# A change to a kernel

A Trainium2 kernel in raw Bass. Each change is traced through the code before it is run; then its result is given, and at the end why.

## The reference

~~~python
import numpy as np
import jax
import jax.numpy as jnp
def _softmax(x, axis=-1):
    return jax.nn.softmax(x, axis=axis)
def _gelu(x):
    return jax.nn.gelu(x, approximate=True)
def _silu(x):
    return jax.nn.silu(x)
def _sigmoid(x):
    return jax.nn.sigmoid(x)
def _layernorm(x, axis=-1, eps=1e-05):
    m = jnp.mean(x, axis=axis, keepdims=True)
    v = jnp.var(x, axis=axis, keepdims=True)
    return (x - m) / jnp.sqrt(v + eps)
def _scatter_add(tgt, idx, src, axis=0):
    return tgt.at[idx].add(src)
def _segment_sum(src, seg, n):
    return jax.ops.segment_sum(src, seg, n)
kernel_name = 'mk_rec_standalone_d1_rec_r8_9c95ec'
def setup_inputs(seed: int=0):
    np.random.seed(seed)
    _w = jnp.asarray
    def _rec_inputs():
        import jax
        import jax.numpy as jnp
        _rk = jax.random.key(seed)
        r_keys = -0.0002422 + 0.999987 * jax.random.normal(jax.random.fold_in(_rk, 1), (2048, 200, 64), jnp.float32)
        r_queries = -0.00356592 + 0.997978 * jax.random.normal(jax.random.fold_in(_rk, 2), (2048, 1, 64), jnp.float32)
        r_mask = jax.random.randint(jax.random.fold_in(_rk, 3), (2048, 200), 0, 2, jnp.int32)
        return (r_keys, r_queries, r_mask)
    r_keys, r_queries, r_mask = _rec_inputs()
    def _L0_rec_setup():
        import jax, jax.numpy as jnp
        import numpy as np
        EPS = 1e-08
        def dice(x, alpha, gamma, beta):
            mean = jnp.mean(x, axis=(0, 1))
            var = jnp.var(x, axis=(0, 1))
            xn = (x - mean) * jax.lax.rsqrt(var + EPS) * gamma + beta
            p = jax.nn.sigmoid(xn)
            return p * x + (1.0 - p) * alpha * x
        key = jax.random.key(seed)
        ks = jax.random.split(key, 8)
        B, L, E = (256, 200, 64)
        H1, H2 = (80, 40)
        inp = {'keys': jax.random.normal(ks[0], (B, L, E), dtype=jnp.float32), 'queries': jax.random.normal(ks[1], (B, 1, E), dtype=jnp.float32), 'mask': jax.random.randint(ks[2], (B, L), 0, 2, dtype=jnp.int32), 'W1': jax.random.normal(ks[3], (4 * E, H1), dtype=jnp.float32) / np.sqrt(4 * E), 'b1': jnp.zeros((H1,), dtype=jnp.float32), 'alpha1': jnp.zeros((H1,), dtype=jnp.float32), 'g1': jnp.ones((H1,), dtype=jnp.float32), 'be1': jnp.zeros((H1,), dtype=jnp.float32), 'W2': jax.random.normal(ks[4], (H1, H2), dtype=jnp.float32) / np.sqrt(H1), 'b2': jnp.zeros((H2,), dtype=jnp.float32), 'alpha2': jnp.zeros((H2,), dtype=jnp.float32), 'g2': jnp.ones((H2,), dtype=jnp.float32), 'be2': jnp.zeros((H2,), dtype=jnp.float32), 'W3': jax.random.normal(ks[5], (H2, 1), dtype=jnp.float32) / np.sqrt(H2), 'b3': jnp.zeros((1,), dtype=jnp.float32), 'alpha3': jnp.zeros((1,), dtype=jnp.float32), 'g3': jnp.ones((1,), dtype=jnp.float32), 'be3': jnp.zeros((1,), dtype=jnp.float32)}
        return inp
    _L0_rec_all = _L0_rec_setup()
    _L0_rec_in = {k: v for k, v in _L0_rec_all.items() if k in ('W1', 'b1', 'alpha1', 'g1', 'be1', 'W2', 'b2', 'alpha2', 'g2', 'be2', 'W3', 'b3', 'alpha3', 'g3', 'be3')}
    del _L0_rec_all
    return {'r_keys': r_keys, 'r_queries': r_queries, 'r_mask': r_mask, 'L0_rec_W1': _L0_rec_in['W1'], 'L0_rec_b1': _L0_rec_in['b1'], 'L0_rec_alpha1': _L0_rec_in['alpha1'], 'L0_rec_g1': _L0_rec_in['g1'], 'L0_rec_be1': _L0_rec_in['be1'], 'L0_rec_W2': _L0_rec_in['W2'], 'L0_rec_b2': _L0_rec_in['b2'], 'L0_rec_alpha2': _L0_rec_in['alpha2'], 'L0_rec_g2': _L0_rec_in['g2'], 'L0_rec_be2': _L0_rec_in['be2'], 'L0_rec_W3': _L0_rec_in['W3'], 'L0_rec_b3': _L0_rec_in['b3'], 'L0_rec_alpha3': _L0_rec_in['alpha3'], 'L0_rec_g3': _L0_rec_in['g3'], 'L0_rec_be3': _L0_rec_in['be3']}
def reference(r_keys, r_queries, r_mask, L0_rec_W1, L0_rec_b1, L0_rec_alpha1, L0_rec_g1, L0_rec_be1, L0_rec_W2, L0_rec_b2, L0_rec_alpha2, L0_rec_g2, L0_rec_be2, L0_rec_W3, L0_rec_b3, L0_rec_alpha3, L0_rec_g3, L0_rec_be3):
    import jax
    import jax.numpy as jnp
    def _L0_rec_ref(keys, queries, mask, W1, b1, alpha1, g1, be1, W2, b2, alpha2, g2, be2, W3, b3, alpha3, g3, be3):
        import jax, jax.numpy as jnp
        import numpy as np
        EPS = 1e-08
        def dice(x, alpha, gamma, beta):
            mean = jnp.mean(x, axis=(0, 1))
            var = jnp.var(x, axis=(0, 1))
            xn = (x - mean) * jax.lax.rsqrt(var + EPS) * gamma + beta
            p = jax.nn.sigmoid(xn)
            return p * x + (1.0 - p) * alpha * x
        B, L, E = keys.shape
        q = jnp.broadcast_to(queries, (B, L, E))
        att_in = jnp.concatenate([q, keys, q - keys, q * keys], axis=-1)
        h = dice(att_in @ W1 + b1, alpha1, g1, be1)
        h = dice(h @ W2 + b2, alpha2, g2, be2)
        s = dice(h @ W3 + b3, alpha3, g3, be3)
        score = jnp.swapaxes(s, 1, 2)
        m = (1 - mask)[:, None, :].astype(score.dtype)
        out = jnp.matmul(score * m, keys)
        return out
    y = _L0_rec_ref(r_keys, r_queries, r_mask, L0_rec_W1, L0_rec_b1, L0_rec_alpha1, L0_rec_g1, L0_rec_be1, L0_rec_W2, L0_rec_b2, L0_rec_alpha2, L0_rec_g2, L0_rec_be2, L0_rec_W3, L0_rec_b3, L0_rec_alpha3, L0_rec_g3, L0_rec_be3)
    return y
_drawn_inputs = setup_inputs
def setup_inputs(seed=0):
    import zlib
    import numpy as np
    out = dict(_drawn_inputs(seed))
    spreads = {'L0_rec_b1': (0.0, 0.1),
     'L0_rec_alpha1': (0.0, 0.1),
     'L0_rec_g1': (1.0, 0.2),
     'L0_rec_be1': (0.0, 0.1),
     'L0_rec_b2': (0.0, 0.1),
     'L0_rec_alpha2': (0.0, 0.1),
     'L0_rec_g2': (1.0, 0.2),
     'L0_rec_be2': (0.0, 0.372)}
    factors = {}
    for name, (base, spread) in spreads.items():
        noise = np.random.default_rng([zlib.crc32(name.encode()), seed]).standard_normal(out[name].shape)
        drawn = base * np.exp(spread * noise) if base else spread * noise
        out[name] = jnp.asarray(drawn.astype(out[name].dtype))
    for name, factor in factors.items():
        out[name] = (out[name] * factor).astype(out[name].dtype)
    return out
~~~

## The kernel

This version passes the check below. Parts that the changes do not touch are left out, as marked.

~~~python
from contextlib import ExitStack
import concourse.bass as bass
from concourse import mybir
F32 = mybir.dt.float32
I32 = mybir.dt.int32
ALU = mybir.AluOpType
ACT = mybir.ActivationFunctionType
P = 128
BATCHES, TOKENS, E = 2048, 200, 64
H1, H2 = 80, 40
EPS = 1e-8
TINY = 2.0 ** -40
BANK = 512
GROUPS = BATCHES // 8
COLS = 4 * TOKENS
RING = 4
# ... lines 17 to 22 stand in the diff
TILES_C = GROUPS // 2
FULL = 16
FULLS = TILES_C // FULL
RING_C = 4
# ... lines 27 to 51 stand in the diff
            return ctx.enter_context(nc.sbuf_tensor(name, shape, dt))
        def sem(name):
            return ctx.enter_context(nc.semaphore(name))
        def sems(name, n):
            return [sem(f"{name}{r}") for r in range(n)]
        psum = ctx.enter_context(nc.psum_tensor("psum", [P, 8, BANK], F32))
        con = sb("con", [P, K_COLS])
        par = sb("par", [P, Q_COLS])
        w1s = sb("w1s", [P, 4, H1])
        wA = sb("wA", [P, H1])
        wArest = sb("wArest", [P, 2 * REST])
# ... lines 63 to 77 stand in the diff
        def cutter(arena):
            at = [0]
            def cut(n):
                at[0] += n
                return arena[:, at[0] - n:at[0]]
            return cut
        cut = cutter(arena_ad)
# ... lines 85 to 88 left out
        qT = cut(GROUPS * 4)
        cMain = cut(GROUPS * 4)
# ... lines 91 to 100 stand in the diff
        x2c = cut(RING_Y * 2 * COLS).rearrange("p (r g n) -> p r g n", r=RING_Y, g=2)
        s3 = cut(n_x3)
        maskI = s3.bitcast(I32)
        x3 = cut(n_x3)
        maskF = cut(n_x3)
        p2 = cut(RING_C * 2 * COLS).rearrange("p (r n) -> p r n", r=RING_C)
        st2 = p2.rearrange("p r n -> p (r n)")[:, 0:12 * GROUPS]
        cut = cutter(arena_bc)
        sT = cut(2 * (BATCHES + 32)).rearrange("p (c n) -> p c n", c=2)
        sU = cut(RING_D * 2 * 64).rearrange("p (r c n) -> p r c n", r=RING_D, c=2)
        oD = arena_bc[:, RING_Y * 2 * COLS + n_x3:][:, 0:2 * RING_D * BANK].rearrange(
            "p (s u n) -> p s u n", s=2, u=RING_D)
        st3 = sb("st3", [P, 6 * FULLS])
        const_loaded = sem("const_loaded")
# ... lines 115 to 122 stand in the diff
        out_stored = sems("out_stored", 2)
        small = sem("small")
        setup_done = sem("setup_done")
        c_ready = sem("c_ready")
        wM_built = sems("wM_built", RING)
        wM_scaled = sems("wM_scaled", RING)
        x1_done = sems("x1_done", RING)
        main_out = sems("main_out", 2)
        rest_out = sems("rest_out", 2)
        st_main_done = sems("st_main_done", RING)
        st_rest_done = sems("st_rest_done", 2)
        stat_in = sem("stat_in")
        stat_sum = sem("stat_sum")
        root_in = sem("root_in")
# ... lines 137 to 144 stand in the diff
        p2_ready = sems("p2_ready", RING_C)
        h2_ready = sems("h2_ready", RING_Y)
        y2_ready = sems("y2_ready", RING_Y)
        pool_c = sem("pool_c")
        mask_ready = sem("mask_ready")
# ... lines 150 to 155 stand in the diff
        sT_out = sems("sT_out", 2)
        sU_ready = sems("sU_ready", RING_D)
        o_done = sems("o_done", RING_D)
        o_out = sems("o_out", RING_D)
        def wait_reuse(eng, s, n):
            if not (isinstance(n, int) and n == 0):
                eng.wait_ge(s, n)
        block = ctx.enter_context(nc.Block())
        @block.sync
        def _(sp):
# ... lines 166 to 190 left out
            for r in range(RING):
                store_x1(BLOCKS - 1, r)
            for r in range(RING):
# ... lines 194 to 239 stand in the diff
            def load_x2(F, t):
                q = t % RING_Y
                if not (isinstance(F, int) and t < RING_Y):
                    use = (FULL // RING_Y) * F + t // RING_Y
                    sp.wait_ge(h2_ready[q], use)
# ... lines 245 to 284 left out
        def _(pool):
            pool.wait_ge(setup_done, 1)
            def add_wB(i, r):
                pool.wait_ge(wM_scaled[r], i + 1)
                pool.tensor_tensor(wM[:, r, :, :], wM[:, r, :, :],
                                   wB[:, :].unsqueeze(1).broadcast_to([P, 4, MCOLS]),
                                   ALU.add).then_inc(wM_built[r], 1)
# ... lines 292 to 309 stand in the diff
                    y = p2[0:2 * H2, q, CUT_C:]
                    pool.tensor_tensor(y, y, beta2, ALU.add).then_inc(pool_c, 1)
# ... lines 312 to 322 stand in the diff
            half = GROUPS * 2
            for n in range(2):
                for h in range(2):
                    rows = slice(64 * h, 64 * h + 64)
# ... lines 327 to 334 left out
            def x1_group(i, r):
# ... lines 336 to 345 left out
                for j in range(4):
                    last = pe.matmul(psum[32 * j:32 * j + 32, 4 + b, s * TOKENS:(s + 1) * TOKENS],
                                     wM[:, r, j, 2 * MAIN:MCOLS], keysA[:, r, j * TOKENS:(j + 1) * TOKENS],
                                     start=True, stop=True)
                last.then_inc(x1_done[r], 1)
            for r in range(RING):
                x1_group(0, r)
# ... lines 353 to 396 stand in the diff
                wait_reuse(pe, x3_out, F)
                for t in range(FULL):
# ... lines 399 to 401 left out
                    for g in range(2):
                        for a in range(2):
# ... lines 404 to 407 left out
                            last = pe.matmul(psum[32 * ct:32 * ct + 32, 0, 0:2 * TOKENS],
                                             w3z[0:2 * H2, 30 - 2 * t:62 - 2 * t],
                                             p2[0:2 * H2, q, c:c + 2 * TOKENS],
                                             start=(t == 0), stop=(t == FULL - 1))
                    last.then_inc(x3_done[q], 1)
# ... lines 413 to 420 stand in the diff
                    pe.wait_ge(sT_out[0], n)
                    pe.wait_ge(sT_out[1], n - 1)
# ... lines 423 to 429 left out
            def unit_sums(i, r):
# ... lines 431 to 437 left out
                last.then_inc(o_done[r], 1)
            for r in range(RING_D):
                unit_sums(0, r)
            with pe.Fori(1, UNITS // RING_D) as i:
                for r in range(RING_D):
# ... lines 443 to 451 stand in the diff
                for j in range(4):
                    last = act.activation(wM[:, r, j, :], wD[:, :], ACT.Identity, bias=0.0,
                                          scale=qT[:, bass.ds(4 * RING * i + 4 * r + j, 1)])
                last.then_inc(wM_scaled[r], 1)
# ... lines 456 to 458 left out
                for r in range(RING):
                    scale_wD(i, r)
# ... lines 461 to 491 stand in the diff
                    q = t % RING_C
                    act.wait_ge(x2c_loaded[t % RING_Y], 16 * ((FULL // RING_Y) * F + (t // RING_Y + 1)))
# ... lines 494 to 500 stand in the diff
                sigmoid2(F)
            root(3)
            act.wait_ge(dice_ready, 3)
# ... lines 504 to 510 stand in the diff
                act.wait_ge(sT_done, n + 1)
                act.copy(sT[0:m, 1, 2 * P * n:2 * P * (n + 1)], psum[0:m, 1 + 2 * (n % 2), 0:2 * P]
                         ).then_inc(sT_out[1], 1)
            act.wait_ge(sT_out[0], FULLS + 1)
            act.wait_ge(sT_out[1], FULLS)
# ... lines 516 to 527 left out
        def _(v):
            steps = [0]
            def link(ins):
                steps[0] += 1
                ins.then_inc(small, 1)
                v.wait_ge(small, steps[0])
# ... lines 534 to 540 stand in the diff
                rows, main, at = slice(64 * h, 64 * h + 64), MAIN * h, REST * h
                link(v.tensor_copy(wArest[rows, at:at + REST], wA[rows, MAIN:H1]))
                for a, b, n in ((main, 0, MAIN), (2 * MAIN + at, MAIN, REST)):
# ... lines 544 to 550 stand in the diff
            link(v.tensor_scalar(cRest, psum[:, 2, 0:GROUPS], par[:, Q_B1B:Q_B1B + 1], None, ALU.add))
            assert steps[0] == SMALL_C
# ... lines 553 to 558 left out
            def block_a(i):
# ... lines 560 to 580 left out
                for b in range(2):
                    v.wait_ge(rest_out[b], i + 1)
                    v.bn_stats(stRest[:, bass.ds(12 * i + 6 * b, 6)], xRest[:, b, :]
                               ).then_inc(st_rest_done[b], 1)
# ... lines 585 to 647 stand in the diff
                if r >= 3:
                    stats_x2(0, r - 3)
# ... lines 650 to 652 left out
                    stats_x2(i if r >= 3 else i - 1, (r - 3) % RING_X)
            for r in (RING_X - 3, RING_X - 2, RING_X - 1):
# ... lines 655 to 704 stand in the diff
            for n in range(FULLS):
# ... lines 706 to 708 left out
            def sums_out(i2, s):
                for r in range(RING_D):
# ... lines 711 to 724 stand in the diff
    from concourse.bass_utils import run_bass_kernel_spmd as run
# ... lines 726 to 733 left out
    keysU = np.ascontiguousarray(
        keys.reshape(*order, TOKENS, E).transpose(0, 5, 2, 4, 1, 3, 6, 7)
        .reshape(UNITS, 4, 8, TOKENS, E).transpose(0, 3, 1, 2, 4)).reshape(UNITS, TOKENS, 4, BANK)
# ... lines 737 to 766 stand in the diff
                    ("w1", w["W1"]), ("params", par), ("consts", con)):
        arrays[name] = np.ascontiguousarray(x)
        args.append(nc.dram_tensor(name, x.shape, mybir.dt.from_np(x.dtype), kind="ExternalInput").ap())
    args.append(nc.dram_tensor("x1_main", (GROUPS, P, COLS), F32, kind="Internal").ap())
    args.append(nc.dram_tensor("x1_rest", (GROUPS // 2, P, 2 * TOKENS), F32, kind="Internal").ap())
    args.append(nc.dram_tensor("x2_dram", (GROUPS, 2 * H2, COLS), F32, kind="Internal").ap())
# ... lines 773 to 777 left out
~~~

## The check

Each version is built for the chip and then run in the instruction-level simulator with its race detector on. The run must end, and the outputs must be finite and agree with the reference within bounds. A version can fail by a data race, a semaphore race, a deadlock, NaN or inf, wrong values, a read of memory that it has not written, or a refusal by the build. The simulator fills memory that was never written with NaN and refuses most reads of bytes that still belong to an earlier tile.

## Change 1, to the kernel above

~~~diff
--- before.py
+++ after.py
@@ -17,6 +17,7 @@
 BLOCKS = GROUPS // RING
 RING_X = 8
 BLOCKS_X = GROUPS // RING_X
+PAIRS = RING_X // 2
 MAIN = 64
 REST = H1 - MAIN
 MCOLS = 2 * H1
@@ -27,25 +28,25 @@
 RING_Y = 8
 UNITS = BATCHES // 32
 RING_D = 4
-POOL_B = 400
 POOL_C = 240
-CUT_B = COLS - POOL_B
 CUT_C = 2 * COLS - POOL_C
 X3_HALF = FULLS * TOKENS
 CHUNKS = (96, 104)
 CH = max(CHUNKS)
+T_A, T_SPREAD, T_VAR, T_ROOT, T_INV, T_NONE = range(4, 16, 2)
 K_ID = 0
 K_GA = K_ID + P
 K_GB = K_GA + P
-K_SA = K_GB + P
-K_SB = K_SA + H1
-K_G2 = K_SB + H1
-K_S2 = K_G2 + P
-K_G3 = K_S2 + 2 * H2
-K_COLS = K_G3 + P
-(Q_B1A, Q_B1B, Q_G1, Q_BE1, Q_AL1, Q_B2, Q_G2, Q_BE2, Q_AL2, Q_W3A, Q_W3B, Q_B3, Q_G3, Q_BE3,
- Q_AL3, Q_W2) = range(16)
-Q_COLS = Q_W2 + H2
+K_G2 = K_GB + P
+K_G3 = K_G2 + P
+K_SEL = K_G3 + P
+K_COLS = K_SEL + 8
+Q_G, Q_BE, Q_AL = 0, 4, 8
+Q_B1A, Q_B1B, Q_B2, Q_B3, Q_W3A, Q_W3B = range(12, 18)
+Q_W2A = 18
+Q_W2B = Q_W2A + H2
+Q_COLS = Q_W2B + H2
+DICE = {1: slice(0, 2), 2: slice(2, 3), 3: slice(3, 4)}
 def mask_dice_attention(nc, keysT, keysU, queriesT, mask, w1, params, consts, x1_main, x1_rest, x2_dram, out):
     with ExitStack() as ctx:
         def sb(name, shape, dt=F32):
@@ -63,15 +64,16 @@
         wB = sb("wB", [P, MCOLS])
         wD = sb("wD", [P, MCOLS])
         tmp = sb("tmp", [P, 16])
-        w2d = sb("w2d", [P, 64])
-        w2a = sb("w2a", [P, 64])
+        w2m = sb("w2m", [P, 2 * H2])
+        w2r = sb("w2r", [P, 4, 2 * H2])
         w3z = sb("w3z", [P, 62])
-        sc1 = sb("sc1", [P, 4])
-        sc2 = sb("sc2", [P, 4])
-        sc3 = sb("sc3", [P, 4])
+        scale = sb("scale", [P, 4])
+        bias = sb("bias", [P, 4])
+        beta = sb("beta", [P, 4])
+        dd = sb("dd", [P, 4])
         n_x3 = FULLS * 2 * TOKENS
         n_ad = max(RING * (COLS + 4 * MCOLS + COLS) + 2 * 2 * TOKENS + 2 * (GROUPS * 4) + GROUPS,
-                   RING_X * 2 * COLS, RING_D * 2 * 4 * BANK)
+                   RING_D * 2 * 4 * BANK)
         n_bc = (RING_Y + RING_C) * 2 * COLS + 3 * n_x3
         arena_ad = sb("arena_ad", [P, n_ad])
         arena_bc = sb("arena_bc", [P, n_bc])
@@ -91,10 +93,12 @@
         cRest = cut(GROUPS)
         cut = cutter(arena_ad)
         keysD = cut(RING_D * 2 * 4 * BANK).rearrange("p (r c t n) -> p r c t n", r=RING_D, c=2, t=4)
-        x1 = cutter(arena_ad)(RING_X * 2 * COLS).rearrange("p (r n) -> p r n", r=RING_X)
         cut = cutter(arena_bc)
-        h1 = cut(RING * 2 * COLS).rearrange("p (r n) -> p r n", r=RING)
+        h1 = cut(RING * COLS).rearrange("p (r n) -> p r n", r=RING)
+        h1r = cut(2 * 2 * TOKENS).rearrange("p (r n) -> p r n", r=2)
         x2 = cut(RING_X * COLS).rearrange("p (r n) -> p r n", r=RING_X)
+        x1 = cut(RING_X * COLS).rearrange("p (r n) -> p r n", r=RING_X)
+        x1r = cut(PAIRS * 2 * TOKENS).rearrange("p (r n) -> p r n", r=PAIRS)
         stMain = cut(6 * 2 * GROUPS)
         stRest = cut(6 * GROUPS // 2)
         cut = cutter(arena_bc)
@@ -115,8 +119,9 @@
         keysA_loaded = sems("keysA_loaded", RING)
         x1main_stored = sems("x1main_stored", RING)
         x1rest_stored = sems("x1rest_stored", 2)
-        x1_loaded = sems("x1_loaded", RING_X)
-        x2_stored = sems("x2_stored", RING_X // 2)
+        x1_loaded = sems("x1_loaded", PAIRS)
+        x1r_loaded = sems("x1r_loaded", PAIRS)
+        x2_stored = sems("x2_stored", PAIRS)
         x2c_loaded = sems("x2c_loaded", RING_Y)
         mask_loaded = sem("mask_loaded")
         keysD_loaded = sems("keysD_loaded", RING_D)
@@ -137,8 +142,10 @@
         root_out = sem("root_out")
         dice_ready = sem("dice_ready")
         p1_ready = sems("p1_ready", RING)
-        h1_ready = sems("h1_ready", RING_X)
-        y1_ready = sems("y1_ready", RING_X)
+        p1r_ready = sems("p1r_ready", 2)
+        h1_ready = sems("h1_ready", RING)
+        h1r_ready = sems("h1r_ready", 2)
+        pool_b = sem("pool_b")
         x2_done = sems("x2_done", RING)
         x2_out = sems("x2_out", RING)
         st2_done = sems("st2_done", RING)
@@ -150,6 +157,7 @@
         xm_ready = sem("xm_ready")
         x3_done = sems("x3_done", RING_C)
         x3_out = sem("x3_out")
+        st3_done = sem("st3_done")
         p3_ready = sem("p3_ready")
         s_ready = sem("s_ready")
         sT_done = sem("sT_done")
@@ -194,46 +202,36 @@
                 sp.wait_ge(x1main_stored[r], 16 * BLOCKS)
             for b in range(2):
                 sp.wait_ge(x1rest_stored[b], 16 * BLOCKS)
-            for r in range(RING):
-                sp.wait_ge(st_main_done[r], BLOCKS)
-            for b in range(2):
-                sp.wait_ge(st_rest_done[b], BLOCKS)
-            def load_x1(i, r):
-                sp.dma_start(x1[0:MAIN, r, :].rearrange("c (h n) -> c h n", h=2),
-                             x1_main[bass.ds(RING_X * i + r, 1), :, :]
-                             .rearrange("a (h c) n -> (a c) h n", h=2)).then_inc(x1_loaded[r], 16)
-                g = r % 2
-                rest = x1_rest[bass.ds(RING_X // 2 * i + r // 2, 1), :, g * TOKENS:(g + 1) * TOKENS]
-                for h in range(2):
-                    sp.dma_start(x1[MAIN:H1, r, h * COLS:(h + 1) * COLS].rearrange("c (j t) -> c j t", j=4),
-                                 rest.rearrange("a (j h c) t -> h (a c) j t", j=4, h=2)[h]
-                                 ).then_inc(x1_loaded[r], 16)
-            def store_x2(i, r):
-                for g in (r - 1, r):
-                    sp.wait_ge(x2_out[g % RING], 2 * i + (r // RING + 1))
-                for h in range(2):
-                    sp.dma_start(x2_dram[bass.ds(RING_X * i + r - 1, 2), h * H2:(h + 1) * H2, :]
-                                 .rearrange("g c n -> c g n"),
-                                 x2[64 * h:64 * h + H2, r - 1:r + 1, :]).then_inc(x2_stored[r // 2], 16)
+            def load_x1(i, b):
+                sp.dma_start(x1[:, 2 * b:2 * b + 2, :],
+                             x1_main[bass.ds(RING_X * i + 2 * b, 2), :, :].rearrange("g p n -> p g n")
+                             ).then_inc(x1_loaded[b], 16)
+                sp.dma_start(x1r[:, b, :], x1_rest[bass.ds(PAIRS * i + b, 1), :, :].rearrange("a p n -> (a p) n")
+                             ).then_inc(x1r_loaded[b], 16)
+            def store_x2(i, b):
+                for r in (2 * b, 2 * b + 1):
+                    sp.wait_ge(x2_out[r % RING], 2 * i + (r // RING + 1))
+                sp.dma_start(x2_dram[bass.ds(RING_X * i + 2 * b, 2), :, :].rearrange("g c n -> c g n"),
+                             x2[0:2 * H2, 2 * b:2 * b + 2, :]).then_inc(x2_stored[b], 16)
             def blocks_b(i, first):
-                for r in range(RING_X):
-                    sp.wait_ge(x2_done[r % RING], 2 * (i - 1) + (r // RING + 1))
-                    load_x1(i, r)
-                    if r == 1:
-                        if not first:
-                            store_x2(i - 2, RING_X - 1)
-                    elif r % 2:
-                        store_x2(i - 1, r - 2)
-            for r in range(RING_X):
-                load_x1(0, r)
+                for b in range(PAIRS):
+                    for r in (2 * b, 2 * b + 1):
+                        sp.wait_ge(x2_done[r % RING], 2 * (i - 1) + (r // RING + 1))
+                    load_x1(i, b)
+                    if b:
+                        store_x2(i - 1, b - 1)
+                    elif not first:
+                        store_x2(i - 2, PAIRS - 1)
+            for b in range(PAIRS):
+                load_x1(0, b)
             blocks_b(1, True)
             with sp.Fori(2, BLOCKS_X) as i:
                 blocks_b(i, False)
-            store_x2(BLOCKS_X - 2, RING_X - 1)
-            for r in range(1, RING_X, 2):
-                store_x2(BLOCKS_X - 1, r)
-            for b in range(RING_X // 2):
-                sp.wait_ge(x2_stored[b], 32 * BLOCKS_X)
+            store_x2(BLOCKS_X - 2, PAIRS - 1)
+            for b in range(PAIRS):
+                store_x2(BLOCKS_X - 1, b)
+            for b in range(PAIRS):
+                sp.wait_ge(x2_stored[b], 16 * BLOCKS_X)
             for r in range(RING):
                 sp.wait_ge(st2_done[r], BLOCKS)
             sp.dma_start(maskI, mask).then_inc(mask_loaded, 16)
@@ -292,18 +290,24 @@
             with pool.Fori(0, BLOCKS) as i:
                 for r in range(RING):
                     add_wB(i, r)
-            def gate1_pool(i, r):
-                pool.wait_ge(p1_ready[r % RING], 2 * i + (r // RING + 1))
-                y = h1[0:H1, r % RING, :].rearrange("p (h n) -> p h n", h=2)[:, :, CUT_B:]
-                pool.tensor_tensor(y, y, x1[0:H1, r, :].rearrange("p (h n) -> p h n", h=2)[:, :, CUT_B:],
-                                   ALU.mult).then_inc(y1_ready[r], 1)
+            beta1r = beta[:, 1:2].broadcast_to([P, 2 * TOKENS])
+            def gate1_rest(i, b):
+                y = h1r[:, b % 2, :]
+                pool.wait_ge(p1r_ready[b % 2], 2 * i + (b // 2 + 1))
+                pool.tensor_tensor(y, y, beta1r, ALU.add).then_inc(pool_b, 1)
+                pool.wait_ge(pool_b, PAIRS * i + (b + 1))
+                pool.tensor_tensor(y, y, x1r[:, b, :], ALU.mult).then_inc(h1r_ready[b % 2], 1)
             with pool.Fori(0, BLOCKS_X) as i:
-                for r in range(RING_X):
-                    gate1_pool(i, r)
-            beta2 = sc2[0:2 * H2, 2:3].broadcast_to([2 * H2, POOL_C])
+                for b in range(PAIRS):
+                    gate1_rest(i, b)
+            beta2 = beta[0:2 * H2, 2:3].broadcast_to([2 * H2, POOL_C])
             pool.wait_ge(mask_loaded, 16)
             pool.tensor_scalar(maskF, maskI, -1.0, 1.0, ALU.mult, ALU.add).then_inc(mask_ready, 1)
-            with pool.Fori(0, FULLS) as F:
+            def unmask(F):
+                n = bass.ds(2 * TOKENS * F, 2 * TOKENS)
+                pool.wait_ge(x3_out, F + 1)
+                pool.tensor_tensor(maskF[:, n], maskF[:, n], x3[:, n], ALU.mult).then_inc(xm_ready, 1)
+            def gate2_pool(F):
                 for t in range(FULL):
                     q = t % RING_C
                     pool.wait_ge(p2_ready[q], (FULL // RING_C) * F + (t // RING_C + 1))
@@ -312,11 +316,13 @@
                     pool.wait_ge(pool_c, FULL * F + (t + 1))
                     pool.tensor_tensor(y, y, x2c[0:2 * H2, t % RING_Y, 1, CUT_C - COLS:], ALU.mult
                                        ).then_inc(y2_ready[t % RING_Y], 1)
-            pool.wait_ge(x3_out, FULLS)
+                    if t == FULL // 2 and not (isinstance(F, int) and F == 0):
+                        unmask(F - 1)
+            gate2_pool(0)
             pool.wait_ge(mask_ready, 1)
-            for n in range(2):
-                pool.tensor_tensor(maskF[:, n * X3_HALF:(n + 1) * X3_HALF], maskF[:, n * X3_HALF:(n + 1) * X3_HALF],
-                                   x3[:, n * X3_HALF:(n + 1) * X3_HALF], ALU.mult).then_inc(xm_ready, 1)
+            with pool.Fori(1, FULLS) as F:
+                gate2_pool(F)
+            unmask(FULLS - 1)
         @block.tensor
         def _(pe):
             pe.wait_ge(setup_done, 1)
@@ -353,44 +359,41 @@
             with pe.Fori(1, BLOCKS) as i:
                 for r in range(RING):
                     x1_group(i, r)
-            def averages(step, outs):
+            def averages(step, rows, terms):
                 pe.wait_ge(stat_in, step)
-                for col, terms in outs:
-                    for n, (k, m, v) in enumerate(terms):
-                        last = pe.matmul(psum[0:m, 6, col:col + 1], con[:, k:k + m], tmp[:, v:v + 1],
-                                         start=(n == 0), stop=(n == len(terms) - 1))
+                for at, k, v in terms:
+                    last = pe.matmul(psum[0:rows, 6, at:at + 1], con[0:rows, k:k + rows], tmp[0:rows, v:v + 1],
+                                     start=True, stop=True)
                 last.then_inc(stat_sum, 1)
             def warm_up():
                 for _ in range(4):
                     pe.matmul(psum[:, 7, :], con[:, 0:P], con[:, 0:BANK], start=True, stop=True)
-            averages(1, [(0, [(K_GA, P, 0)]), (3, [(K_GB, P, 2)])])
-            averages(2, [(1, [(K_SA, H1, 0), (K_SB, H1, 2)]), (2, [(K_SA, H1, 4), (K_SB, H1, 6)])])
+            averages(1, P, [(0, K_GA, 0), (1, K_GB, 2)])
+            averages(2, P, [(2, K_GA, T_SPREAD), (3, K_GB, T_SPREAD + 1)])
             warm_up()
             pe.wait_ge(dice_ready, 1)
             def x2_group(i, r):
-                q = r % RING
+                q, b = r % RING, (r // 2) % 2
                 wait_reuse(pe, x2_out[q], 2 * i + r // RING)
-                pe.wait_ge(h1_ready[r], i + 1)
-                x = (h1[0:H1, q, :], x1[0:H1, r, :])
+                pe.wait_ge(h1_ready[q], 2 * i + (r // RING + 1))
                 for a in range(2):
-                    if a == 1:
-                        pe.wait_ge(y1_ready[r], i + 1)
-                    for h in range(2):
-                        c = h * COLS + a * (COLS // 2)
-                        pe.matmul(psum[64 * h:64 * h + 64, 2 * q + a, 0:COLS // 2], w2d[0:H1, :],
-                                  x[0][:, c:c + COLS // 2], start=True, stop=(a == 0))
-                for h in range(2):
-                    last = pe.matmul(psum[64 * h:64 * h + 64, 2 * q + 1, COLS // 2 - POOL_B:COLS // 2],
-                                     w2a[0:H1, :], x[1][:, h * COLS + CUT_B:(h + 1) * COLS],
-                                     start=False, stop=True)
+                    pe.matmul(psum[0:2 * H2, 2 * q + a, 0:2 * TOKENS], w2m[:, :],
+                              h1[:, q, a * 2 * TOKENS:(a + 1) * 2 * TOKENS], start=True, stop=False)
+                if r % 2 == 0:
+                    pe.wait_ge(h1r_ready[b], 2 * i + (r // RING + 1))
+                for j in range(4):
+                    c = (j % 2) * TOKENS
+                    last = pe.matmul(psum[0:2 * H2, 2 * q + j // 2, c:c + TOKENS], w2r[:, j, :],
+                                     h1r[:, b, (r % 2) * TOKENS:(r % 2 + 1) * TOKENS],
+                                     start=False, stop=(j % 2 == 1))
                 last.then_inc(x2_done[q], 1)
             for r in range(RING_X):
                 x2_group(0, r)
             with pe.Fori(1, BLOCKS_X) as i:
                 for r in range(RING_X):
                     x2_group(i, r)
-            averages(3, [(0, [(K_G2, P, 0)])])
-            averages(4, [(1, [(K_S2, 2 * H2, 0)]), (2, [(K_S2, 2 * H2, 4)])])
+            averages(3, 2 * H2, [(0, K_G2, 0)])
+            averages(4, 2 * H2, [(2, K_G2, T_SPREAD)])
             warm_up()
             pe.wait_ge(dice_ready, 2)
             def x3_full(F):
@@ -413,8 +416,8 @@
             x3_full(0)
             with pe.Fori(1, FULLS) as F:
                 x3_full(F)
-            averages(5, [(0, [(K_G3, P, 0)])])
-            averages(6, [(1, [(K_G3, P, 4)])])
+            averages(5, P, [(0, K_G3, 0)])
+            averages(6, P, [(2, K_G3, T_SPREAD)])
             for n in range(FULLS):
                 pe.wait_ge(s_ready, n + 1)
                 if n >= 2:
@@ -443,9 +446,11 @@
                     unit_sums(i, r)
         @block.scalar
         def _(act):
-            def root(n):
+            def root(n, rows=P):
+                w = DICE[n].stop - DICE[n].start
                 act.wait_ge(root_in, n)
-                act.activation(tmp[:, 9:10], tmp[:, 8:9], ACT.Sqrt).then_inc(root_out, 1)
+                act.activation(tmp[0:rows, T_ROOT:T_ROOT + w], tmp[0:rows, T_VAR:T_VAR + w], ACT.Sqrt
+                               ).then_inc(root_out, 1)
             def scale_wD(i, r):
                 wait_reuse(act, x1_done[r], i)
                 act.wait_ge(setup_done, 1)
@@ -461,31 +466,39 @@
             root(1)
             act.wait_ge(dice_ready, 1)
             def sigmoid1(i, r):
-                q = r % RING
-                act.wait_ge(x1_loaded[r], 48 * i + 48)
+                q, b = r % RING, r // 2
+                if r % 2 == 0:
+                    act.wait_ge(x1r_loaded[b], 16 * i + 16)
+                    wait_reuse(act, x2_done[(2 * b + 1) % RING], 2 * i + b // 2)
+                    act.activation(h1r[:, b % 2, :], x1r[:, b, :], ACT.Sigmoid, bias=bias[:, 1:2],
+                                   scale=scale[:, 1:2]).then_inc(p1r_ready[b % 2], 1)
+                    act.wait_ge(x1_loaded[b], 16 * i + 16)
                 wait_reuse(act, x2_done[q], 2 * i + r // RING)
-                act.activation(h1[0:H1, q, :], x1[0:H1, r, :], ACT.Sigmoid, bias=sc1[0:H1, 1:2],
-                               scale=sc1[0:H1, 0:1]).then_inc(p1_ready[q], 1)
+                act.activation(h1[:, q, :], x1[:, r, :], ACT.Sigmoid, bias=bias[:, 0:1],
+                               scale=scale[:, 0:1]).then_inc(p1_ready[q], 1)
             def x2_from_psum(i, r):
                 q, use = r % RING, 2 * i + r // RING
                 act.wait_ge(x2_done[q], use + 1)
-                wait_reuse(act, x2_stored[r // 2], 32 * i)
+                wait_reuse(act, x2_stored[r // 2], 16 * i)
                 if not (isinstance(i, int) and i == 0):
                     act.wait_ge(st2_done[q], 2 * (i - 1) + (r // RING + 1))
-                act.activation(x2[:, r, :].rearrange("p (a n) -> p a n", a=2),
-                               psum[:, 2 * q:2 * q + 2, 0:COLS // 2], ACT.Identity,
-                               bias=par[:, Q_B2:Q_B2 + 1]).then_inc(x2_out[q], 1)
-            for r in range(RING_X):
-                sigmoid1(0, r)
-                if r >= 2:
-                    x2_from_psum(0, r - 2)
-            with act.Fori(1, BLOCKS_X) as i:
+                act.activation(x2[0:2 * H2, r, :].rearrange("p (a n) -> p a n", a=2),
+                               psum[0:2 * H2, 2 * q:2 * q + 2, 0:2 * TOKENS], ACT.Identity,
+                               bias=par[0:2 * H2, Q_B2:Q_B2 + 1]).then_inc(x2_out[q], 1)
+            def block_b(i):
                 for r in range(RING_X):
                     sigmoid1(i, r)
-                    x2_from_psum(i if r >= 2 else i - 1, (r - 2) % RING_X)
+                    if r >= 2:
+                        x2_from_psum(i, r - 2)
+                    elif not (isinstance(i, int) and i == 0):
+                        x2_from_psum(i - 1, r + RING_X - 2)
+            block_b(0)
+            block_b(1)
+            with act.Fori(2, BLOCKS_X) as i:
+                block_b(i)
             for r in (RING_X - 2, RING_X - 1):
                 x2_from_psum(BLOCKS_X - 1, r)
-            root(2)
+            root(2, 2 * H2)
             act.wait_ge(dice_ready, 2)
             def sigmoid2(F):
                 for t in range(FULL):
@@ -494,7 +507,7 @@
                     wait_reuse(act, x3_done[q], (FULL // RING_C) * F + t // RING_C)
                     act.activation(p2[0:2 * H2, q, :],
                                    x2c[0:2 * H2, t % RING_Y, :, :].rearrange("p g n -> p (g n)"),
-                                   ACT.Sigmoid, bias=sc2[0:2 * H2, 1:2], scale=sc2[0:2 * H2, 0:1]
+                                   ACT.Sigmoid, bias=bias[0:2 * H2, 2:3], scale=scale[0:2 * H2, 2:3]
                                    ).then_inc(p2_ready[q], 1)
             sigmoid2(0)
             with act.Fori(1, FULLS) as F:
@@ -504,7 +517,7 @@
             act.wait_ge(mask_ready, 1)
             for n in range(4):
                 part = slice(n * X3_HALF // 2, (n + 1) * X3_HALF // 2)
-                act.activation(s3[:, part], x3[:, part], ACT.Sigmoid, bias=sc3[:, 1:2], scale=sc3[:, 0:1]
+                act.activation(s3[:, part], x3[:, part], ACT.Sigmoid, bias=bias[:, 3:4], scale=scale[:, 3:4]
                                ).then_inc(p3_ready, 1)
             m = CHUNKS[1]
             for n in range(FULLS):
@@ -534,7 +547,7 @@
             def col(k, rows=P):
                 return tmp[0:rows, k:k + 1]
             v.wait_ge(const_loaded, 80)
-            for t in (wB, wD, wArest, w2d, w2a, w3z, tmp):
+            for t in (wB, wD, wArest, w2m, w3z, tmp):
                 link(v.memset(t[:, :], 0.0))
             link(v.tensor_tensor(wA[:, :], w1s[:, 0, :], w1s[:, 2, :], ALU.add))
             for h in range(2):
@@ -544,7 +557,23 @@
                     link(v.tensor_tensor(wB[rows, a:a + n], w1s[rows, 1, b:b + n], w1s[rows, 2, b:b + n],
                                          ALU.subtract))
                     link(v.tensor_copy(wD[rows, a:a + n], w1s[rows, 3, b:b + n]))
-            v.memset(tmp[:, 15:16], 0.0).then_inc(setup_done, 1)
+            alpha, t4 = par[:, Q_AL:Q_AL + 4], tmp[:, 0:4]
+            link(v.tensor_scalar(dd[:, :], alpha, -1.0, 1.0, ALU.mult, ALU.add))
+            link(v.tensor_scalar(t4, dd[:, :], 0.0, TINY, ALU.is_equal, ALU.mult))
+            link(v.tensor_tensor(dd[:, :], dd[:, :], t4, ALU.add))
+            link(v.reciprocal(t4, dd[:, :]))
+            link(v.tensor_tensor(beta[:, :], t4, alpha, ALU.mult))
+            for h in range(2):
+                rows = slice(64 * h, 64 * h + 64)
+                link(v.tensor_scalar(w2m[rows, h * H2:(h + 1) * H2], par[rows, Q_W2A:Q_W2A + H2], dd[rows, 0:1],
+                                     None, ALU.mult))
+            link(v.tensor_tensor(w2r[:, :, :].rearrange("p j (h o) -> p (j h) o", h=2),
+                                 con[:, K_SEL:K_SEL + 8].unsqueeze(2).broadcast_to([P, 8, H2]),
+                                 par[:, Q_W2B:Q_W2B + H2].unsqueeze(1).broadcast_to([P, 8, H2]), ALU.mult))
+            link(v.tensor_scalar(w2r[:, :, :], w2r[:, :, :], dd[:, 1:2], None, ALU.mult))
+            link(v.tensor_scalar(w3z[0:2 * H2, 30:32], par[0:2 * H2, Q_W3A:Q_W3A + 2], dd[0:2 * H2, 2:3],
+                                 None, ALU.mult))
+            v.memset(tmp[:, T_NONE:T_NONE + 1], 0.0).then_inc(setup_done, 1)
             v.wait_ge(c_ready, 1)
             link(v.tensor_scalar(cMain.rearrange("p (a n) -> p a n", a=2), psum[:, 0:2, 0:2 * GROUPS],
                                  par[:, Q_B1A:Q_B1A + 1], None, ALU.add))
@@ -585,63 +614,54 @@
             block_a(0)
             with v.Fori(1, BLOCKS) as i:
                 block_a(i)
-            def finish(layer, gamma, beta, sc):
-                link(v.tensor_scalar(col(8), col(8), EPS, None, ALU.add))
-                v.memset(tmp[:, 15:16], 0.0).then_inc(root_in, 1)
+            def signal(s):
+                v.memset(tmp[:, T_NONE:T_NONE + 1], 0.0).then_inc(s, 1)
+            def dice(layer, rows=P):
+                cols = DICE[layer]
+                w = cols.stop - cols.start
+                def col(at):
+                    return tmp[0:rows, at:at + w]
+                means = tmp[0:rows, 0:2 * w].rearrange("p (w k) -> p k w", k=2)
+                signal(stat_in)
+                v.wait_ge(stat_sum, 2 * layer - 1)
+                mean = psum[0:rows, 6, 0:w]
+                link(v.tensor_tensor(col(T_A), means[:, 0, :], mean, ALU.subtract))
+                link(v.tensor_tensor(col(T_A), col(T_A), col(T_A), ALU.mult))
+                link(v.tensor_tensor(col(T_SPREAD), col(T_A), means[:, 1, :], ALU.add))
+                signal(stat_in)
+                v.wait_ge(stat_sum, 2 * layer)
+                link(v.tensor_scalar(col(T_VAR), psum[0:rows, 6, 2:2 + w], EPS, None, ALU.add))
+                signal(root_in)
                 v.wait_ge(root_out, layer)
-                link(v.reciprocal(col(11), col(9)))
-                link(v.tensor_tensor(col(12), col(11), col(11), ALU.mult))
-                link(v.tensor_tensor(col(12), col(12), col(8), ALU.mult))
-                link(v.tensor_scalar(col(12), col(12), -0.5, 1.5, ALU.mult, ALU.add))
-                link(v.tensor_tensor(col(11), col(11), col(12), ALU.mult))
-                link(v.tensor_tensor(sc[:, 0:1], col(11), par[:, gamma:gamma + 1], ALU.mult))
-                link(v.tensor_tensor(col(12), col(10), sc[:, 0:1], ALU.mult))
-                link(v.tensor_tensor(sc[:, 1:2], par[:, beta:beta + 1], col(12), ALU.subtract))
-            def guarded(alpha, sc):
-                link(v.tensor_scalar(col(12), par[:, alpha:alpha + 1], -1.0, 1.0, ALU.mult, ALU.add))
-                link(v.tensor_scalar(col(13), col(12), 0.0, TINY, ALU.is_equal, ALU.mult))
-                link(v.tensor_tensor(col(12), col(12), col(13), ALU.add))
-                link(v.reciprocal(col(13), col(12)))
-                link(v.tensor_tensor(sc[:, 2:3], col(13), par[:, alpha:alpha + 1], ALU.mult))
-            def signal(s):
-                v.memset(tmp[:, 15:16], 0.0).then_inc(s, 1)
-            def spread(src_mean, src_var, avg, dst):
-                link(v.tensor_tensor(col(7), col(src_mean), psum[:, 6, avg:avg + 1], ALU.subtract))
-                link(v.tensor_tensor(col(7), col(7), col(7), ALU.mult))
-                link(v.tensor_tensor(col(dst), col(7), col(src_var), ALU.add))
+                link(v.reciprocal(col(T_INV), col(T_ROOT)))
+                link(v.tensor_tensor(col(T_A), col(T_INV), col(T_INV), ALU.mult))
+                link(v.scalar_tensor_tensor(out=col(T_A), in0=col(T_A), scalar=-0.5, in1=col(T_VAR),
+                                            op0=ALU.mult, op1=ALU.mult))
+                link(v.scalar_tensor_tensor(out=col(T_A), in0=col(T_A), scalar=1.5, in1=col(T_INV),
+                                            op0=ALU.add, op1=ALU.mult))
+                link(v.tensor_tensor(scale[0:rows, cols], col(T_A), par[0:rows, Q_G:Q_G + 4][:, cols], ALU.mult))
+                link(v.tensor_tensor(col(T_A), mean, scale[0:rows, cols], ALU.mult))
+                link(v.tensor_tensor(bias[0:rows, cols], par[0:rows, Q_BE:Q_BE + 4][:, cols], col(T_A),
+                                     ALU.subtract))
+                signal(dice_ready)
             for r in range(RING):
                 v.wait_ge(st_main_done[r], BLOCKS)
             for b in range(2):
                 v.wait_ge(st_rest_done[b], BLOCKS)
             link(v.bn_aggr(tmp[:, 0:2], stMain))
             link(v.bn_aggr(tmp[:, 2:4], stRest))
-            signal(stat_in)
-            v.wait_ge(stat_sum, 1)
-            spread(0, 1, 0, 4)
-            spread(2, 3, 3, 6)
-            signal(stat_in)
-            v.wait_ge(stat_sum, 2)
-            link(v.tensor_copy(col(10, H1), psum[0:H1, 6, 1:2]))
-            link(v.tensor_copy(col(8, H1), psum[0:H1, 6, 2:3]))
-            finish(1, Q_G1, Q_BE1, sc1)
-            guarded(Q_AL1, sc1)
-            link(v.tensor_scalar(w2d[0:H1, 0:H2], par[0:H1, Q_W2:Q_W2 + H2], tmp[0:H1, 12:13], None, ALU.mult))
-            link(v.tensor_scalar(w2a[0:H1, 0:H2], par[0:H1, Q_W2:Q_W2 + H2], par[0:H1, Q_AL1:Q_AL1 + 1], None,
-                                 ALU.mult))
-            signal(dice_ready)
+            dice(1)
             def gate1(i, r):
                 q = r % RING
                 v.wait_ge(p1_ready[q], 2 * i + (r // RING + 1))
-                p = h1[0:H1, q, :].rearrange("p (h n) -> p h n", h=2)[:, :, 0:CUT_B]
-                x = x1[0:H1, r, :].rearrange("p (h n) -> p h n", h=2)[:, :, 0:CUT_B]
-                v.scalar_tensor_tensor(out=p, in0=p, scalar=sc1[0:H1, 2:3], in1=x, op0=ALU.add, op1=ALU.mult
-                                       ).then_inc(h1_ready[r], 1)
+                v.scalar_tensor_tensor(out=h1[:, q, :], in0=h1[:, q, :], scalar=beta[:, 0:1], in1=x1[:, r, :],
+                                       op0=ALU.add, op1=ALU.mult).then_inc(h1_ready[q], 1)
             def stats_x2(i, r):
                 q = r % RING
                 v.wait_ge(x2_out[q], 2 * i + (r // RING + 1))
                 for a in range(2):
-                    last = v.bn_stats(st2[:, bass.ds(12 * (RING_X * i + r) + 6 * a, 6)],
-                                      x2[:, r, a * 2 * TOKENS:(a + 1) * 2 * TOKENS])
+                    last = v.bn_stats(st2[0:2 * H2, bass.ds(12 * (RING_X * i + r) + 6 * a, 6)],
+                                      x2[0:2 * H2, r, a * 2 * TOKENS:(a + 1) * 2 * TOKENS])
                 last.then_inc(st2_done[q], 1)
             for r in range(RING_X):
                 gate1(0, r)
@@ -655,50 +675,38 @@
                 stats_x2(BLOCKS_X - 1, r)
             for r in range(RING):
                 v.wait_ge(st2_done[r], BLOCKS)
-            link(v.bn_aggr(tmp[:, 0:2], st2))
-            signal(stat_in)
-            v.wait_ge(stat_sum, 3)
-            spread(0, 1, 0, 4)
-            signal(stat_in)
-            v.wait_ge(stat_sum, 4)
-            link(v.tensor_copy(col(10, 2 * H2), psum[0:2 * H2, 6, 1:2]))
-            link(v.tensor_copy(col(8, 2 * H2), psum[0:2 * H2, 6, 2:3]))
-            finish(2, Q_G2, Q_BE2, sc2)
-            guarded(Q_AL2, sc2)
-            link(v.tensor_scalar(w3z[0:2 * H2, 30:32], par[0:2 * H2, Q_W3A:Q_W3A + 2], tmp[0:2 * H2, 12:13],
-                                 None, ALU.mult))
-            signal(dice_ready)
-            with v.Fori(0, FULLS) as F:
+            link(v.bn_aggr(tmp[0:2 * H2, 0:2], st2[0:2 * H2, :]))
+            dice(2, 2 * H2)
+            def stats_x3(F):
+                v.wait_ge(x3_out, F + 1)
+                v.bn_stats(st3[:, bass.ds(6 * F, 6)], x3[:, bass.ds(2 * TOKENS * F, 2 * TOKENS)]
+                           ).then_inc(st3_done, 1)
+            def gate2(F):
                 for t in range(FULL):
                     q = t % RING_C
                     v.wait_ge(p2_ready[q], (FULL // RING_C) * F + (t // RING_C + 1))
                     v.scalar_tensor_tensor(out=p2[0:2 * H2, q, 0:CUT_C], in0=p2[0:2 * H2, q, 0:CUT_C],
-                                           scalar=sc2[0:2 * H2, 2:3],
+                                           scalar=beta[0:2 * H2, 2:3],
                                            in1=x2c[0:2 * H2, t % RING_Y, :, :].rearrange("p g n -> p (g n)")[:, 0:CUT_C],
                                            op0=ALU.add, op1=ALU.mult).then_inc(h2_ready[t % RING_Y], 1)
+                    if t == FULL // 2 and not (isinstance(F, int) and F == 0):
+                        stats_x3(F - 1)
                 v.wait_ge(x3_done[(FULL - 1) % RING_C], (FULL // RING_C) * F + FULL // RING_C)
                 v.tensor_scalar(x3[:, bass.ds(2 * TOKENS * F, 2 * TOKENS)], psum[:, 0, 0:2 * TOKENS],
                                 par[:, Q_B3:Q_B3 + 1], None, ALU.add).then_inc(x3_out, 1)
-            v.wait_ge(x3_out, FULLS)
-            for F in range(FULLS):
-                link(v.bn_stats(st3[:, 6 * F:6 * F + 6], x3[:, 2 * TOKENS * F:2 * TOKENS * (F + 1)]))
+            gate2(0)
+            with v.Fori(1, FULLS) as F:
+                gate2(F)
+            stats_x3(FULLS - 1)
+            v.wait_ge(st3_done, FULLS)
             link(v.bn_aggr(tmp[:, 0:2], st3[:, :]))
-            signal(stat_in)
-            v.wait_ge(stat_sum, 5)
-            link(v.tensor_copy(col(10), psum[:, 6, 0:1]))
-            spread(0, 1, 0, 4)
-            signal(stat_in)
-            v.wait_ge(stat_sum, 6)
-            link(v.tensor_copy(col(8), psum[:, 6, 1:2]))
-            finish(3, Q_G3, Q_BE3, sc3)
-            guarded(Q_AL3, sc3)
-            signal(dice_ready)
+            dice(3)
             quarter = X3_HALF // 2
             for n in range(4):
                 part = slice(n * quarter, (n + 1) * quarter)
                 v.wait_ge(p3_ready, n + 1)
-                v.wait_ge(xm_ready, n // 2 + 1)
-                v.scalar_tensor_tensor(out=s3[:, part], in0=s3[:, part], scalar=sc3[:, 2:3], in1=maskF[:, part],
+                v.wait_ge(xm_ready, 2 * n + 2)
+                v.scalar_tensor_tensor(out=s3[:, part], in0=s3[:, part], scalar=beta[:, 3:4], in1=maskF[:, part],
                                        op0=ALU.add, op1=ALU.mult).then_inc(s_ready, 2)
             m = CHUNKS[0]
             v.memset(sT[:, :, BATCHES:BATCHES + 32], 0.0).then_inc(sT_out[0], 1)
@@ -711,14 +719,14 @@
                     if r == 0:
                         wait_reuse(v, out_stored[s], 16 * 8 * i2)
                     v.wait_ge(o_done[r], 2 * i2 + (s + 1))
-                    v.tensor_scalar(oD[:, s, r, :], psum[:, 4 + r, :], tmp[:, 12:13], None, ALU.mult
+                    v.tensor_scalar(oD[:, s, r, :], psum[:, 4 + r, :], dd[:, 3:4], None, ALU.mult
                                     ).then_inc(o_out[r], 1)
             for s in range(2):
                 sums_out(0, s)
             with v.Fori(1, UNITS // RING_D // 2) as i2:
                 for s in range(2):
                     sums_out(i2, s)
-SMALL_C = 20
+SMALL_C = 29
 def kernel(**inputs):
     import numpy as np
     import concourse.bacc as bacc
@@ -737,30 +745,30 @@
     maskU = np.ascontiguousarray(mask.reshape(*order, TOKENS).transpose(2, 4, 1, 3, 0, 5, 6)
                                  ).reshape(P, FULLS * 2 * TOKENS)
     par = np.zeros((P, Q_COLS), f32)
-    par[:, Q_B1A] = np.tile(w["b1"][:MAIN], 2)
-    par[:, Q_B1B] = np.tile(w["b1"][MAIN:], 8)
-    for at, name in ((Q_G1, "g1"), (Q_BE1, "be1"), (Q_AL1, "alpha1")):
-        par[:H1, at] = w[name]
+    def main(v):
+        return np.tile(v[:MAIN], (2,) + (1,) * (v.ndim - 1))
+    def rest(v):
+        return np.tile(v[MAIN:], (8,) + (1,) * (v.ndim - 1))
+    for at, name in ((Q_G, "g"), (Q_BE, "be"), (Q_AL, "alpha")):
+        par[:, at], par[:, at + 1] = main(w[name + "1"]), rest(w[name + "1"])
+        par[:2 * H2, at + 2] = np.tile(w[name + "2"], 2)
+        par[:, at + 3] = np.tile(w[name + "3"], P)
+    par[:, Q_B1A], par[:, Q_B1B] = main(w["b1"]), rest(w["b1"])
+    par[:2 * H2, Q_B2] = np.tile(w["b2"], 2)
+    par[:, Q_B3] = np.tile(w["b3"], P)
     for h in range(2):
-        par[64 * h:64 * h + H2, Q_B2] = w["b2"]
         par[H2 * h:H2 * h + H2, Q_W3A + h] = w["W3"][:, 0]
-    for at, name in ((Q_G2, "g2"), (Q_BE2, "be2"), (Q_AL2, "alpha2")):
-        par[:2 * H2, at] = np.tile(w[name], 2)
-    for at, name in ((Q_B3, "b3"), (Q_G3, "g3"), (Q_BE3, "be3"), (Q_AL3, "alpha3")):
-        par[:, at] = np.tile(w[name], P)
-    par[:H1, Q_W2:] = w["W2"]
+    par[:, Q_W2A:Q_W2A + H2], par[:, Q_W2B:Q_W2B + H2] = main(w["W2"]), rest(w["W2"])
     con = np.zeros((P, K_COLS), f32)
     p = np.arange(P)
     chA, chB = p % MAIN, MAIN + p % REST
-    ch2 = np.where(p % 64 < H2, p % 64, -1 - p)
+    ch2 = np.where(p < 2 * H2, p % H2, -1 - p)
     con[:, K_ID:K_ID + P] = np.eye(P)
     con[:, K_GA:K_GA + P] = (chA[:, None] == chA) / 2
     con[:, K_GB:K_GB + P] = (chB[:, None] == chB) / 8
-    con[:, K_SA:K_SA + H1] = (chA[:, None] == np.arange(H1)) / 2
-    con[:, K_SB:K_SB + H1] = (chB[:, None] == np.arange(H1)) / 8
     con[:, K_G2:K_G2 + P] = (ch2[:, None] == ch2) / 2
-    con[:, K_S2:K_S2 + 2 * H2] = (ch2[:, None] == np.arange(2 * H2) % H2) / 2
     con[:, K_G3:K_G3 + P] = 1 / P
+    con[:, K_SEL:K_SEL + 8] = p[:, None] // REST == np.arange(8)
     nc = bacc.Bacc("TRN2", target_bir_lowering=False, num_devices=1)
     arrays, args = {}, []
     for name, x in (("keysT", keysT), ("keysU", keysU), ("queriesT", queriesT), ("mask", maskU),
~~~

### Trace

1. Hunks in order.
 - Constants: `PAIRS` = 4; new `T_*`, `K_*`, `Q_*` columns; `DICE` slices.
 - SBUF: `w2m`, `w2r`, `scale`, `bias`, `beta`, `dd` replace `w2d`, `w2a`, `sc1..3`; `x1` moves to `arena_bc`; `h1r`, `x1r` are new.
 - Semaphores: `x1_loaded` per pair; `x1r_loaded`, `p1r_ready`, `h1r_ready`, `pool_b`, `st3_done` added; `y1_ready` removed.
 - SP: pair loads and stores; the `st_main_done`/`st_rest_done` waits go.
 - Pool: `gate1_rest`, `unmask` inside pass C.
 - PE: `averages` with one matmul per column, `x2_group` on rows 0:80.
 - ACT: `root` with width, `sigmoid1` with a rest part, `block_b`.
 - DVE: weights prepared in setup, `dice`, `stats_x3` inside pass C; `SMALL_C` = 29.
 - Host: `par`, `con`.

2. Arena layout, in floats. Phase B of `arena_bc`: `h1` 0–3200, `h1r` –4000, `x2` –10400, `x1` –16800, `x1r` –18400, `stMain` –21472, `stRest` –22240. Pass C: `x2c` 0–12800, `s3`/`maskI` –16000, `x3` –19200, `maskF` –22400, `p2` –28800, with `st2` at 22400–25472. Is `st2` clear of `stRest`? 22240 < 22400, so yes. `n_ad` stays at the 16384 of `keysD`.

3. Removed SP waits. They protected `xMain`/`xRest` in `arena_ad` from the load of `x1`. Now `x1` lies in `arena_bc`, where phase A writes only `stMain` and `stRest`, from 18400 on. The DRAM order is still held by `x1main_stored` and `x1rest_stored`. A `keysD` load after pass B is covered transitively: SP waits `st2_done`, and DVE waited `st_main_done` and `st_rest_done` before that. The `keysD` load lines are left out; old `x1` already shared that arena, so they had to follow pass B.

4. `maskI` (12800–16000) now lands on `x1`. SP first waits `st2_done[r]` = BLOCKS, which follows every `x2_out`, thus every `x2_done`, thus every `h1_ready`: all reads of `x1` are over. `x1r` under `x3` follows likewise through `h1r_ready`. The later `x2c` loads over `h1`, `x2` and `x1` come after these waits too.

5. Load counts. `load_x1(i, b)` adds 16 to each of two semaphores; ACT waits `16 * i + 16`. A reload waits `x2_done` of both groups of block i-1; the even group waited `h1r_ready`, so Pool has read `x1r`. One transfer is in flight per semaphore.

6. `h1r` slot reuse: `wait_reuse(act, x2_done[(2 * b + 1) % RING], 2 * i + b // 2)`. For b=2, i=0: `x2_done[1]` ≥ 1, group 1, the last reader of slot 0. For b=3: `x2_done[3]` ≥ 1, group 3. For b=0, i=1: `x2_done[1]` ≥ 2, group 5. At i=31, b=3: `x2_done[3]` ≥ 63, group 3 of that block. Each is the right reader. Pool's second op waits `pool_b` at `PAIRS * i + (b + 1)`, and PE waits `h1r_ready[b]` at `2 * i + (r // RING + 1)`, matching two uses per block.

7. Can the stronger wait deadlock? At (0, r=4) ACT needs group 1, which needs gates of r=0,1 only. At (1, r=2) ACT needs group 7; PE there needs `x2_out[3]` ≥ 1, given by `x2_from_psum(0, 3)` at r=5. At (i, r=6) ACT needs (i,3); PE needs `x2_out[3]` ≥ 2i, given at (i, r=1), and DVE needs `stats_x2(i-1, 7)`, also given there. SP at i=2, b=0 loads after groups (1,0),(1,1), then stores (0,3); ACT runs `sigmoid1(2,0)` first, then `x2_from_psum(1,6)` waits `x2_stored[3]` ≥ 16. The chain advances. The tail stores (30,3), then block 31: 32 stores per pair, 16·32.

8. `x2_group` PSUM: banks 2q and 2q+1. The start matmul covers columns 0:400, rows 0:80; the four others accumulate into columns 0:200 and 200:400. The Trainium skill says a first matmul clears the bank's bits over its quadrants and sets those of its columns, so the rest add. Does opening the second bank clear the first? No: the region is one bank. Bank reuse waits `x2_out[q]`.

9. Weights. Rest rows are (j h c), so `p // 16` = 2j+h; `w2r` viewed as (j h) o times `K_SEL` selects exactly that block, with `par` row W2[64+p%16]. `w2m` puts half h in columns 40h. Gate: (p+α/(1−α))·x with weights scaled by 1−α equals dice. `memset` zeroes `w2m`; `w2r` is written whole. Partitions and columns 0, 1, 2, 3 of `dd` match the host's `par`.

10. `SMALL_C`: 6 memsets + 1 + 2·5 = 17; +5 for `dd` to `beta` = 22; +2 `w2m`, +2 `w2r`, +1 `w3z` = 27; two more = 29. The assertion holds.

11. `dice`. Layer 1: `means` picks columns 0,2 and 1,3; PSUM 0,1 hold averages. The second step starts fresh groups in bank 6: are the means lost? The skill says only the bits are cleared and the data stays, and the two matmuls per step on distinct columns already read back that way. Does PE overwrite bank 6 before the late read `mean * scale`? `x2_group` waits `dice_ready` 1, signalled after the linked `bias`; `warm_up` uses bank 7. Layers 2 and 3 gate PE by `dice_ready` 2 and, through `s_ready`, 3. Each `tensor_tensor` takes at most one PSUM input. The three-step Newton form gives inv·(1.5−0.5·var·inv²). The counters run `stat_in` 1..6, `root_in` 1..3.

12. Host averages: `K_G2` for p<80 pairs p%40, weight 1/2, and only 80 rows are contracted. `tmp` rows 0:80 are written by `bn_aggr`, and `st2` rows 0:80 are all written.

13. Pass C. Pool at t=8 of F waits `x3_out` ≥ F, made by DVE at the end of F−1, whose tiles Pool had finished; no cycle. `unmask` reads `x3` slice F−1 while DVE writes slice F. A quarter is 800 = two slices, and `xm_ready` ≥ 2n+2 names slices 2n, 2n+1. `st3_done` reaches 8. `maskF` writes follow Pool's own `mask_ready` wait before the first `unmask`. Final scaling uses `dd[:, 3:4]`, never rewritten.

14. Space: about 189 KB per partition, below the ≈208 KiB limit.

15. Weighing: the riskiest new access is the load into `x1` in `arena_bc` and its overlap with `maskI`; the `st2_done` waits close it. Next is the `h1r` ring, closed by its `x2_done` wait. No fault is found; a pass is forecast.

Verdict before the run: it passes the check (chance of passing: 86 in 100).

### Result

The version passed the check.

## Why change 1 passed

A near version gave wrong values:

~~~text
output 0 (2048, 1, 64): relative error 1.288e+00 (under 2e-2 is asked for); farthest at (98, 0, 21): -73.68269348144531 for -32.20927047729492
~~~

From that version to this one:

~~~diff
--- before.py
+++ after.py
@@ -486,12 +486,15 @@
                                psum[0:2 * H2, 2 * q:2 * q + 2, 0:2 * TOKENS], ACT.Identity,
                                bias=par[0:2 * H2, Q_B2:Q_B2 + 1]).then_inc(x2_out[q], 1)
-            for r in range(RING_X):
-                sigmoid1(0, r)
-                if r >= 2:
-                    x2_from_psum(0, r - 2)
-            with act.Fori(1, BLOCKS_X) as i:
+            def block_b(i):
                 for r in range(RING_X):
                     sigmoid1(i, r)
-                    x2_from_psum(i if r >= 2 else i - 1, (r - 2) % RING_X)
+                    if r >= 2:
+                        x2_from_psum(i, r - 2)
+                    elif not (isinstance(i, int) and i == 0):
+                        x2_from_psum(i - 1, r + RING_X - 2)
+            block_b(0)
+            block_b(1)
+            with act.Fori(2, BLOCKS_X) as i:
+                block_b(i)
             for r in (RING_X - 2, RING_X - 1):
                 x2_from_psum(BLOCKS_X - 1, r)
@@ -717,5 +720,5 @@
                         wait_reuse(v, out_stored[s], 16 * 8 * i2)
                     v.wait_ge(o_done[r], 2 * i2 + (s + 1))
-                    v.tensor_scalar(oD[:, s, r, :], psum[:, 4 + r, :], tmp[:, 12:13], None, ALU.mult
+                    v.tensor_scalar(oD[:, s, r, :], psum[:, 4 + r, :], dd[:, 3:4], None, ALU.mult
                                     ).then_inc(o_out[r], 1)
             for s in range(2):
~~~

The riskiest spot is a stale scratch column. The old kernel scaled the output by `tmp[:, 12:13]`, where `guarded(Q_AL3, sc3)` had left the guarded 1 − alpha3. This change moves those factors into `dd` and renumbers `tmp`: `range(4, 16, 2)` makes `T_INV` = 12, so after `dice(3)` column 12 holds `v.reciprocal(col(T_INV), col(T_ROOT))`, about 1/sqrt(var) of layer 3. The line that keeps the result right is `v.tensor_scalar(oD[:, s, r, :], psum[:, 4 + r, :], dd[:, 3:4], None, ALU.mult`; `dd` is filled in setup and not rewritten.

The near version still read `tmp[:, 12:13]`. Its message fits a single factor: -73.68 / -32.21 is about 2.288, and the relative error 1.288 is 2.288 − 1. Here alpha3 is zero, so the right factor is 1, and 2.288 corresponds to a standard deviation of about 0.437.

The other difference, peeling `block_b(1)`, changes no value: with i = 1 the near version's extra waits come to 16·0 and 2·(−1) + 2 = 0. The deciding rule comes from the code: a column must still hold what its reader expects.

On a chip. No chip run of this version is shown, and a pass in the simulator leaves that open.

The trace in hindsight. The forecast was right. Step 13 decided the deciding line: "Final scaling uses `dd[:, 3:4]`, never rewritten", together with step 9's account of 1 − alpha. It did not mention that column 12 had become `T_INV`, and the weighing named the `x1` overlap as the riskiest access instead; that access is indeed closed by the `st2_done` waits. The arena offsets, the `SMALL_C` sum of 29, the `h1r` waits up to 63 and the 32 stores per pair all recount. Step 3 rested partly on the left-out `keysD` load lines; the simulator pass settles that doubt for the checker. A nonzero alpha3 is not run.

To carry over. When a change renumbers scratch columns or moves a value to a new tile, look up each remaining literal index, such as `tmp[:, 12:13]`, and check which value its column holds at the time of that read.
